# A change to a kernel

A Trainium2 kernel in Tile for eight cores. Each change is traced through the code before it is run; then its result is given, and at the end why.

## The inputs

From the reference program:

~~~python
kernel_name = 'mk_xattn_ffn_d1_seqx_r4_768578'
~~~

The reference program's inputs, by name, type and shape, before any split over the cores:

~~~text
x: bfloat16 [4, 512, 256]
ctx_1024: bfloat16 [4, 512, 256]
L0_xattn_Wq: bfloat16 [256, 256]
L0_xattn_bq: bfloat16 [256]
L0_xattn_Wk: bfloat16 [256, 256]
L0_xattn_bk: bfloat16 [256]
L0_xattn_Wv: bfloat16 [256, 256]
L0_xattn_bv: bfloat16 [256]
L0_xattn_Wo: bfloat16 [256, 256]
L0_xattn_bo: bfloat16 [256]
L0_ffn_norm_w: bfloat16 [256]
L0_ffn_wq: bfloat16 [256, 2048]
L0_ffn_keys: bfloat16 [8, 64, 2, 128]
L0_ffn_expert_down: bfloat16 [4096, 256]
L0_ffn_expert_up: bfloat16 [4096, 256]
~~~

## The kernel

This version passes the check below.

~~~python
import concourse.bass as bass
import concourse.tile as tile
from concourse import mybir
from concourse.masks import make_identity
dt = mybir.dt
A = mybir.AluOpType
AF = mybir.ActivationFunctionType
F32, F32R, BF16, F16, I32 = dt.float32, dt.float32r, dt.bfloat16, dt.float16, dt.int32
AX = mybir.AxisListType
EPS = 1e-5
SHIFT = 4.0
REC_MIN, REC_MAX = 1.0 / 60000, 20.0
SPLIT = (32, 0, 16, 0, 32, 0, 32, 16)
R8 = ("core_a", "core_b", "hbm")
def input_shard_spec():
    return {
        "x": (("core_a", "core_b"), "hbm", None),
        "ctx_1024": (("core_a", "core_b"), None, None),
        "L0_ffn_wq": (None, R8),
        "L0_ffn_keys": (R8, None, None, None),
        "L0_ffn_expert_down": (R8, None),
    }
def kernel(tc, ins, outs):
    nc = tc.nc
    with tc.sbuf_pool(name="cst", bufs=1) as cst, tc.sbuf_pool(name="wk", bufs=2) as wk, tc.psum_pool(
        name="ps", bufs=1
    ) as pp:
        with tc.manual_schedule():
            unsafe = body(tc, ins, outs, cst, wk, pp, False)
        with tc.If(unsafe > 0):
            with tc.manual_schedule():
                body(tc, ins, outs, cst, wk, pp, True)
def body(tc, ins, outs, cst, wk, pp, safe):
    nc = tc.nc
    V, S, G, T = nc.vector, nc.scalar, nc.gpsimd, nc.tensor
    x_in = ins["x"][0]
    c_in = ins["ctx_1024"][0]
    GROUPS = [list(range(8))]
    def sb(name, shape, d=BF16, tag=None):
        return cst.tile(shape, d, name=name, **({"tag": tag} if tag else {}))
    def pbig(name="big"):
        return pp.tile([128, 1024], F32, name=name, tag="big", bufs=2)
    def pone(d=F32, n=512):
        return pp.tile([128, n], d, name="one", tag="one", bufs=3)
    def pacc(name):
        return pp.tile([128, 512], F32, name=name, tag="acc", bufs=1)
    xs = sb("xs", [128, 2, 256])
    cs = sb("cs", [128, 4, 256])
    w_k, w_q, w_v, w_o = (sb(n, [128, 2, 256]) for n in ("w_k", "w_q", "w_v", "w_o"))
    rows = sb("rows", [4, 256])
    borow = sb("borow", [1, 256])
    nwb = sb("nwb", [128, 256])
    wq2 = sb("wq2", [128, 2, 256])
    keys = sb("keys", [64, 256])
    dn = sb("dn", [128, 4, 256])
    up = sb("up", [128, 32, 256])
    def ld(eng, t, src):
        eng.dma_start(out=t, in_=src)
    def wsrc(n):
        return ins[n].rearrange("(k p) n -> p k n", p=128)
    ld(nc.sync, xs[:], x_in.rearrange("(n p) d -> p n d", p=128))
    ld(nc.scalar, w_q[:], wsrc("L0_xattn_Wq"))
    ld(nc.sync, cs[:], c_in.rearrange("(n p) d -> p n d", p=128))
    ld(nc.sync, w_k[:], wsrc("L0_xattn_Wk"))
    for i, n in enumerate(("L0_xattn_bq", "L0_xattn_bk", "L0_xattn_bv", "L0_ffn_norm_w")):
        ld(nc.sync, rows[i : i + 1, :], ins[n][:].unsqueeze(0))
    ld(nc.sync, w_v[:], wsrc("L0_xattn_Wv"))
    ld(nc.sync, keys[:], ins["L0_ffn_keys"].rearrange("h n p d -> (h n) (p d)"))
    ld(nc.sync, wq2[:], wsrc("L0_ffn_wq"))
    ld(nc.sync, w_o[:], wsrc("L0_xattn_Wo"))
    ld(nc.sync, borow[:], ins["L0_xattn_bo"][:].unsqueeze(0))
    ld(nc.sync, dn[:], ins["L0_ffn_expert_down"].rearrange("(a b) d -> b a d", b=128))
    ld(nc.sync, nwb[:], ins["L0_ffn_norm_w"][:].unsqueeze(0).broadcast_to([128, 256]))
    usrc = ins["L0_ffn_expert_up"].rearrange("(j p) d -> p j d", j=32)
    def load_up():
        for i in range(2):
            ld(nc.scalar, up[:, 16 * i : 16 * i + 16, :], usrc[:, 16 * i : 16 * i + 16, :])
    zer = sb("zer", [128, 512], BF16)
    V.memset(zer[:], 0.0)
    idb = sb("idb", [128, 128], BF16)
    make_identity(nc, idb[:])
    mhalf = sb("mhalf", [128, 2], F32)
    V.memset(mhalf[:], -0.5)
    nshift = sb("nshift", [128, 1], F32)
    V.memset(nshift[:], -SHIFT)
    m0 = sb("m0", [128, 8], F32)
    V.memset(m0[:], 1.0)
    avg = sb("avg", [128, 128], BF16)
    V.memset(avg[:], -1.0 / 256)
    idf = sb("idf", [128, 128], F32)
    make_identity(nc, idf[:])
    def warm(k):
        ps = pone()
        for _ in range(k):
            T.matmul(ps[:], zer[:, 0:128], zer[:], start=True, stop=True)
    warm(4)
    xmv = sb("xmv", [128, 2, 2], F32)
    xve = sb("xve", [128, 2], F32)
    xrs = sb("xrs", [128, 2], F32)
    xT = sb("xT", [128, 2, 256])
    xps = pone(BF16, 1024)
    for n in range(2):
        for k in range(2):
            T.transpose(xps[:, 256 * k + 128 * n : 256 * k + 128 * n + 128], xs[:, n, 128 * k : 128 * k + 128], idb[:])
    for n in range(2):
        st = wk.tile([128, 6], F32, name="st")
        V.bn_stats(st[:], xs[:, n, :])
        V.bn_aggr(xmv[:, n, :], st[:])
        if n == 0:
            V.tensor_copy(xT[:].rearrange("p k t -> p (k t)"), xps[:, 0:512])
    V.tensor_scalar(xve[:], xmv[:, :, 1], EPS, None, A.add)
    G.tensor_tensor(xrs[:], xve[:], mhalf[:], A.pow)
    msk = sb("msk", [128, 8], F32)
    G.affine_select(out=m0[:], in_=m0[:], pattern=[[-16, 8]], compare_op=A.is_ge, fill=0.0, base=0, channel_multiplier=1)
    G.affine_select(out=msk[:], in_=m0[:], pattern=[[16, 8]], compare_op=A.is_ge, fill=0.0, base=15, channel_multiplier=-1)
    vaug = sb("vaug", [128, 4, 16, 17], F16)
    G.memset(vaug[:], 1.0)
    qp = pbig("qp")
    qp1 = pacc("qp1")
    for dst, lhs in (
        (qp[:, 0:256], [avg[:], avg[:]]),
        (qp[:, 256:512], [xT[:, k, 0:128] for k in range(2)]),
        (qp1[:, 0:256], [xT[:, k, 128:256] for k in range(2)]),
    ):
        for k in range(2):
            T.matmul(dst, lhs[k], w_q[:, k, :], start=(k == 0), stop=(k == 1))
    cT = sb("cT", [128, 2, 512], tag="ev0")
    for k in range(2):
        ps = pone(BF16, 1024)
        for n in range(4):
            T.transpose(ps[:, 128 * n : 128 * n + 128], cs[:, n, 128 * k : 128 * k + 128], idb[:])
        S.copy(cT[:, k, :], ps[:, 0:512])
    bcol = sb("bcol", [128, 2, 4], F32)
    bps = pone(BF16, 1024)
    for g in range(2):
        T.transpose(bps[:, 4 * g : 4 * g + 4], rows[:, 128 * g : 128 * g + 128], idb[:4, :4])
    kT = sb("kT", [128, 2, 512], F32R, tag="ev1")
    qbd = sb("qbd", [128, 2, 2, 8, 128], F32R, tag="sh4")
    qT = sb("qT", [128, 2, 128], F32)
    xsum = sb("xsum", [128, 2], F32)
    wmean = sb("wmean", [128, 256], F32)
    qrow = wk.tile([128, 2, 256], F32, name="qrow", tag="gs", bufs=3)
    def kproj(g):
        ps = pone()
        for k in range(2):
            T.matmul(ps[:], w_k[:, k, 128 * g : 128 * g + 128], cT[:, k, :], start=(k == 0), stop=(k == 1))
        S.activation(kT[:, g, :], ps[:], AF.Identity, bias=bcol[:, g, 1:2])
    V.tensor_scalar(xsum[:], xmv[:, :, 0], 256.0, None, A.mult)
    V.tensor_copy(wmean[:], qp[:, 0:256])
    def qnorm(n):
        V.scalar_tensor_tensor(
            qrow[:, n, :], wmean[:], xsum[:, n : n + 1], qp1[:, 0:256] if n else qp[:, 256:512], A.mult, A.add
        )
        V.tensor_scalar(qrow[:, n, :], qrow[:, n, :], xrs[:, n : n + 1], None, A.mult)
        ps = pone()
        for g in range(2):
            T.transpose(ps[:, 128 * g : 128 * g + 128], qrow[:, n, 128 * g : 128 * g + 128], idf[:])
        return ps
    qt0 = qnorm(0)
    V.tensor_copy(bcol[:], bps[:, 0:8].rearrange("p (g f) -> p g f", g=2))
    kproj(0)
    kproj(1)
    for g in range(2):
        for hf in range(2):
            V.scalar_tensor_tensor(
                qbd[:, 0, g, 4 * hf : 4 * hf + 4],
                qt0[:, 128 * g : 128 * g + 128].unsqueeze(1).broadcast_to([128, 4, 128]),
                bcol[:, g, 0:1],
                msk[:, 4 * hf : 4 * hf + 4].unsqueeze(2).broadcast_to([128, 4, 128]),
                A.add,
                A.mult,
            )
    def qbd1():
        qt1 = qnorm(1)
        for g in range(2):
            V.tensor_scalar(qT[:, g, :], qt1[:, 128 * g : 128 * g + 128], bcol[:, g, 0:1], None, A.add)
            G.tensor_tensor(
                qbd[:, 1, g],
                qT[:, g, :].unsqueeze(1).broadcast_to([128, 8, 128]),
                msk[:].unsqueeze(2).broadcast_to([128, 8, 128]),
                A.mult,
            )
    iop = sb("iop", [128, 128, 4], BF16)
    iok = sb("iok", [128, 64], I32)
    Ps = {}
    ops = {}
    def block(b):
        if safe:
            return
        n, g, kb = b // 8, b // 4 % 2, b % 4
        if b % 4 == 0:
            Ps[n, g] = wk.tile([128, 4, 8, 128], F16, name="P", bufs=4)
        ps = pbig()
        for hf in range(2):
            T.matmul(
                ps[:, 512 * hf : 512 * hf + 512],
                kT[:, g, 128 * kb : 128 * kb + 128],
                qbd[:, n, g, 4 * hf : 4 * hf + 4, :],
                start=True,
                stop=True,
            )
        S.activation(Ps[n, g][:, kb].rearrange("p h t -> p (h t)"), ps[:], AF.Exp, bias=nshift[:], scale=0.25)
    def rowmax_attention(n):
        ops[n] = pacc("ops")
        buf = wk.tile([128, 4096], F16, name="P", tag="P", bufs=4)
        idh, pq, pt = buf[:, 0:128], buf[:, 512:1024], buf[:, 1024:1536]
        V.tensor_copy(idh, idb[:])
        mx = wk.tile([128, 1], F32, name="mx")
        for hh in range(16):
            g, h = hh // 8, hh % 8
            ps = pbig()
            T.matmul(ps[:, 0:512], qbd[:, n, g, h, :], kT[:, g, :], start=True, stop=True)
            V.tensor_reduce(mx[:], ps[:, 0:512], AX.X, A.max)
            V.tensor_scalar(mx[:], mx[:], -0.25, None, A.mult)
            S.activation(pq, ps[:, 0:512], AF.Exp, bias=mx[:], scale=0.25)
            tp = pp.tile([128, 2048], F16, name="big", tag="big", bufs=2)
            for kb in range(4):
                T.transpose(tp[:, 128 * kb : 128 * kb + 128], pq[:, 128 * kb : 128 * kb + 128], idh)
            V.tensor_copy(pt, tp[:, 0:512])
            for kb in range(4):
                T.matmul(
                    ops[n][:, 17 * hh : 17 * hh + 17], pt[:, 128 * kb : 128 * kb + 128], vaug[:, kb, hh, :], start=(kb == 0), stop=(kb == 3)
                )
    def pv(n, g, h0=0, h1=8):
        if safe:
            if g == 1:
                rowmax_attention(n)
            return
        if n not in ops:
            ops[n] = pacc("ops")
        for h in range(h0, h1):
            hh = 8 * g + h
            for kb in range(4):
                T.matmul(ops[n][:, 17 * hh : 17 * hh + 17], Ps[n, g][:, kb, h, :], vaug[:, kb, hh, :], start=(kb == 0), stop=(kb == 3))
    def values(n):
        ps = pone()
        for k in range(2):
            T.matmul(ps[:, 0:256], cT[:, k, 128 * n : 128 * n + 128], w_v[:, k, :], start=(k == 0), stop=(k == 1))
        V.tensor_copy(vaug[:, n, :, 0:16], ps[:, 0:256].rearrange("p (h d) -> p h d", h=16))
    wqT = sb("wqT", [128, 2, 2, 128])
    kyT = sb("kyT", [128, 2, 64])
    wpay = sb("wpay", [128, 2, 256])
    ew = sb("ew", [128, 8, 2, 2, 2, 64], tag="sh7")
    def fold1():
        ps = pone(BF16, 1024)
        for p in range(2):
            for k in range(2):
                i = 2 * p + k
                T.transpose(ps[:, 128 * i : 128 * i + 128], wq2[:, k, 128 * p : 128 * p + 128], idb[:])
            T.transpose(ps[:, 512 + 64 * p : 576 + 64 * p], keys[:, 128 * p : 128 * p + 128], idb[:64, :64])
        V.tensor_copy(kyT[:].rearrange("d p n -> d (p n)"), ps[:, 512:640])
        V.tensor_copy(wqT[:].rearrange("d p k e -> d (p k e)"), ps[:, 0:512])
    def fold2():
        ps = pone()
        for k in range(2):
            for p in range(2):
                i = 2 * k + p
                T.matmul(ps[:, 64 * i : 64 * i + 64], wqT[:, p, k, :], kyT[:, p, :], start=True, stop=True)
        for k in range(2):
            sl = slice(128 * k, 128 * k + 128)
            V.tensor_scalar(wpay[:, 0, sl], ps[:, sl], bcol[:, k, 3:4], None, A.mult)
            V.scalar_tensor_tensor(wpay[:, 1, sl], ps[:, sl], bcol[:, k, 3:4], wpay[:, 0, sl], A.mult, A.subtract)
        dst = ew[:].rearrange("q r a k p n -> q r (a k p n)")
        src = wpay[:].rearrange("q a f -> q (a f)")
        with tc.collective(replica_groups=GROUPS, shared_outs=[dst], sems=1) as cc:
            (recv,) = cc.sems
            cc.remote_dma_broadcast_einops(dst, src, remote_sem=recv, repeat="R p f -> S p R f")
            cc.wait_inc(recv, 16, acquire=[dst])
    dpay = sb("dpay", [128, 2, 4, 128])
    ed = sb("ed", [128, 8, 2, 4, 128])
    def down1():
        ps = pone(BF16, 1024)
        for k in range(2):
            for a in range(4):
                i = 4 * k + a
                T.transpose(ps[:, 128 * i : 128 * i + 128], dn[:, a, 128 * k : 128 * k + 128], idb[:])
        return ps
    def down2(ps):
        V.tensor_copy(dpay[:].rearrange("d k j p -> d (k j p)"), ps[:])
        dst = ed[:].rearrange("q r k j p -> q r (k j p)")
        src = dpay[:].rearrange("q k j p -> q (k j p)")
        with tc.collective(replica_groups=GROUPS, shared_outs=[dst], sems=1) as cc:
            (recv,) = cc.sems
            cc.remote_dma_broadcast_einops(dst, src, remote_sem=recv, repeat="R p f -> S p R f")
            cc.wait_inc(recv, 16, acquire=[dst])
    wor = sb("wor", [128, 2, 257], F32R)
    wm = sb("wm", [128, 2], F32)
    xc = sb("xc", [128, 2, 256], F32)
    bvr = sb("bvr", [128, 2, 128])
    ones = sb("ones", [1, 128])
    V.memset(ones[:], 1.0)
    bb = sb("bb", [128, 256], F32)
    def bias(dst, start, stop, m=128):
        T.matmul(dst, ones[:, 0:m], borow[:], start=start, stop=False)
        for k in range(2):
            T.matmul(dst, bvr[:, k, 0:m], w_o[:, k, :], start=False, stop=stop and k == 1)
    def prep_o():
        G.tensor_copy(wor[:, :, 0:256], w_o[:])
        V.tensor_reduce(wm[:], w_o[:], AX.X, A.add)
        V.tensor_scalar(wor[:, :, 256], wm[:], 1.0 / 256, None, A.mult)
    xb = wk.tile([128, 2, 256], F32, name="xb", tag="gs", bufs=3)
    def center1():
        ps = pone()
        bias(ps[:, 0:256], True, True)
        V.tensor_copy(bb[:], ps[:, 0:256])
        for n in range(2):
            G.tensor_tensor(xb[:, n, :], xs[:, n, :], bb[:], A.add)
    def center2(n):
        st = wk.tile([128, 6], F32, name="st")
        V.bn_stats(st[:], xb[:, n, :])
        mv = wk.tile([128, 2], F32, name="mv")
        V.bn_aggr(mv[:], st[:])
        G.tensor_tensor(xc[:, n, :], xb[:, n, :], mv[:, 0:1].broadcast_to([128, 256]), A.subtract)
    xnTb = sb("xnTb", [128, 2, 256], BF16)
    yhT = sb("yhT", [128, 2, 2, 128])
    ylT = sb("ylT", [128, 2, 2, 128])
    comb = sb("comb", [128, 2], F32)
    wsc = sb("wsc", [128, 2], F32)
    s89 = sb("s89", [128, 2], F32)
    V.memset(s89[:], 8.0 / 9)
    for c in range(8):
        if SPLIT[c]:
            t0 = 32 * (c % 4)
            V.memset(s89[t0 : t0 + SPLIT[c], c // 4 : c // 4 + 1], 1.0)
    pqc = sb("pqc", [128, 32, 128])
    dcol = sb("dcol", [128, 8, 128])
    oT = sb("oT", [128, 2, 2, 128], F32R)
    pks = {}
    decs = {}
    recs = sb("recs", [128, 2, 16], F32)
    flag = sb("flag", [128, 4], F32)
    def range_check():
        V.tensor_reduce(flag[:, 0:1], recs[:].rearrange("p n h -> p (n h)"), AX.X, A.max)
        V.tensor_reduce(flag[:, 1:2], recs[:].rearrange("p n h -> p (n h)"), AX.X, A.min)
        V.tensor_scalar(flag[:, 2:3], flag[:, 0:1], REC_MAX, None, A.is_gt)
        V.scalar_tensor_tensor(flag[:, 3:4], flag[:, 1:2], REC_MIN, flag[:, 2:3], A.is_lt, A.add)
    def chain(n):
        ov = ops[n][:, 0:272].rearrange("p (h e) -> p h e", e=17)
        rec = recs[:, n, :]
        V.reciprocal(rec, ov[:, :, 16])
        o = wk.tile([128, 256], F32, name="o")
        V.tensor_tensor(
            o[:].rearrange("p (h d) -> p h d", h=16), ov[:, :, 0:16], rec.unsqueeze(2).broadcast_to([128, 16, 16]), A.mult
        )
        ps = pone()
        for k in range(2):
            T.transpose(ps[:, 128 * k : 128 * k + 128], o[:, 128 * k : 128 * k + 128], idf[:])
        yield
        cp = S.copy if n else V.tensor_copy
        cp(oT[:, n].rearrange("p k t -> p (k t)"), ps[:, 0:256])
        pa = pone()
        for k in range(2):
            T.matmul(pa[:, 0:257], oT[:, n, k, :], wor[:, k, :], start=(k == 0), stop=(k == 1))
        yield
        y = wk.tile([128, 256], F32, name="y")
        V.scalar_tensor_tensor(y[:], pa[:, 0:256], pa[:, 256:257], xc[:, n, :], A.subtract, A.add)
        pt = pone()
        for k in range(2):
            T.transpose(pt[:, 128 * k : 128 * k + 128], y[:, 128 * k : 128 * k + 128], idf[:])
        yield
        ptv = pt[:, 0:256].rearrange("p (k t) -> p k t", k=2)
        cp(yhT[:, n], ptv)
        V.tensor_tensor(ylT[:, n], ptv, yhT[:, n], A.subtract)
        pk = pks[n] = wk.tile([128, 16, 64], F32, name="pk")
        sps = []
        for p in range(2):
            sp = pone()
            sps.append(sp)
            i = 0
            for t, hl in ((yhT, 0), (yhT, 1), (ylT, 0)):
                for k in range(2):
                    T.matmul(sp[:], t[:, n, k, :], ew[:, :, hl, k, p, :], start=(i == 0), stop=(i == 5))
                    i += 1
            if p == 0:
                yield
        st = wk.tile([128, 6], F32, name="st")
        V.bn_stats(st[:], y[:])
        mv = wk.tile([128, 2], F32, name="mv")
        V.bn_aggr(mv[:], st[:])
        rs = wk.tile([128, 1], F32, name="rs")
        V.tensor_scalar(rs[:], mv[:, 1:2], 1.0 + EPS, EPS * EPS, A.mult, A.add)
        G.tensor_tensor(comb[:, n : n + 1], rs[:], mhalf[:, 0:1], A.pow)
        G.tensor_tensor(wsc[:, n : n + 1], comb[:, n : n + 1], s89[:, n : n + 1], A.mult)
        yn = wk.tile([128, 256], F32, name="yn", bufs=1)
        G.tensor_tensor(yn[:], y[:], comb[:, n : n + 1].broadcast_to([128, 256]), A.mult)
        yb = wk.tile([128, 256], BF16, name="yb")
        G.tensor_tensor(yb[:], yn[:], nwb[:], A.mult)
        yield
        for p in range(2):
            if p:
                yield
            V.scalar_tensor_tensor(
                pk[:, 8 * p : 8 * p + 8, :].bitcast(I32),
                sps[p][:].rearrange("p (a b) -> p a b", b=64).bitcast(I32),
                -64,
                iok[:].unsqueeze(1).broadcast_to([128, 8, 64]),
                A.bitwise_and,
                A.bitwise_or,
            )
        yield
        pt = pone(BF16, 1024)
        for k in range(2):
            T.transpose(pt[:, 128 * k : 128 * k + 128], yb[:, 128 * k : 128 * k + 128], idb[:])
        S.copy(xnTb[:, :, 128 * n : 128 * n + 128], pt[:, 0:256].rearrange("p (k t) -> p k t", k=2))
        yield
    dTs = {}
    def route(n):
        pk = pks[n]
        v = wk.tile([128, 16, 16], F32, name="v")
        def top16(dst, src, tmp, i0, cnt):
            for i in range(cnt):
                V.max(dst[:, i0 + i, 0:8], src[:, i0 + i, :])
            for i in range(cnt):
                V.match_replace(tmp[:, i, :], dst[:, i0 + i, 0:8], src[:, i0 + i, :], -3.0e38)
            for i in range(cnt):
                V.max(dst[:, i0 + i, 8:16], tmp[:, i, :])
        for i0 in range(0, 16, 2):
            if i0 % 4 == 0:
                pk2 = wk.tile([128, 4, 64], F32, name="pk2", bufs=1)
            top16(v, pk, pk2[:, i0 % 4 : i0 % 4 + 2, :], i0, 2)
            yield
        v1 = v[:, 0:8, :]
        v2 = v[:, 8:16, :]
        lb = wk.tile([128, 5, 8], F32, name="lb")
        i1 = wk.tile([128, 8, 16], I32, name="i1")
        i2 = wk.tile([128, 8, 16], I32, name="i2")
        c0 = wk.tile([128, 8], F32, name="c0")
        c1 = wk.tile([128, 8], F32, name="c1")
        c = wk.tile([128, 8], F32, name="c")
        u = wk.tile([128, 8, 16], F32, name="u")
        sm = wk.tile([128, 8, 62], F32, name="sm", bufs=1)
        ei = wk.tile([128, 8, 62], I32, name="ei", bufs=1)
        sp = wk.tile([128, 8, 62], F32, name="sp", bufs=1)
        sls = []
        off = 0
        for a0, na, nb in ((0, 2, 16), (2, 2, 5), (4, 4, 3), (8, 8, 1)):
            sls.append((slice(off, off + na * nb), a0, na, nb))
            off += na * nb
        def pairs(dst, x, y, g, op, eng=V):
            sl, a0, na, nb = sls[g]
            shp = [128, 8, na, nb]
            eng.tensor_tensor(
                dst[:, :, sl].rearrange("p h (a b) -> p h a b", a=na),
                x[:, :, a0 : a0 + na].unsqueeze(3).broadcast_to(shp),
                y[:, :, 0:nb].unsqueeze(2).broadcast_to(shp),
                op,
            )
        V.tensor_scalar(i1[:], v1.bitcast(I32), 63, 6, A.bitwise_and, A.logical_shift_left)
        V.tensor_scalar(i2[:], v2.bitcast(I32), 63, None, A.bitwise_and)
        for i, (a, b) in enumerate(((3, 3), (15, 0), (0, 15), (7, 1), (1, 7))):
            V.tensor_tensor(lb[:, i, :], v1[:, :, a], v2[:, :, b], A.add)
        pairs(ei, i1, i2, 0, A.add, G)
        pairs(ei, i1, i2, 3, A.bitwise_or)
        V.tensor_reduce(c0[:], lb[:].rearrange("p i h -> p h i"), AX.X, A.max)
        pairs(ei, i1, i2, 2, A.bitwise_or)
        V.tensor_scalar(c1[:], c0[:], 65.0 / 64, None, A.mult)
        pairs(ei, i1, i2, 1, A.bitwise_or)
        V.scalar_tensor_tensor(c[:], c0[:], 63.0 / 64, c1[:], A.mult, A.min)
        yield
        V.tensor_tensor(u[:], v1, c[:].unsqueeze(2).broadcast_to([128, 8, 16]), A.subtract)
        for g in (3, 2, 1, 0):
            pairs(sm, u, v2, g, A.add)
        yield
        w = wk.tile([128, 8, 16], F32, name="w")
        for hh in range(2):
            hs = slice(4 * hh, 4 * hh + 4)
            V.scalar_tensor_tensor(
                sp[:, hs, :].rearrange("p a b -> p (a b)").bitcast(I32),
                sm[:, hs, :].rearrange("p a b -> p (a b)").bitcast(I32),
                -4096,
                ei[:, hs, :].rearrange("p a b -> p (a b)"),
                A.bitwise_and,
                A.bitwise_or,
            )
        yield
        for h0 in (0, 4):
            sp2 = wk.tile([128, 4, 62], F32, name="sp2", bufs=1)
            top16(w, sp, sp2, h0, 4)
            yield
        dec = decs[n] = wk.tile([128, 3, 128], BF16, name="dec")
        di = wk.tile([128, 2, 128], I32, name="di", bufs=1)
        ws = wk.tile([128, 8, 16], F32, name="ws")
        wf = w[:].rearrange("p h k -> p (h k)")
        V.tensor_scalar(di[:, 0, :], wf.bitcast(I32), 127, None, A.bitwise_and)
        V.tensor_scalar(di[:, 1, :], wf.bitcast(I32), 0xF80, 7, A.bitwise_and, A.logical_shift_right)
        V.tensor_tensor(ws[:], w[:], c[:].unsqueeze(2).broadcast_to([128, 8, 16]), A.add)
        (S.copy if n else V.tensor_copy)(dec[:, 0:2, :], di[:])
        V.tensor_scalar(dec[:, 2, :], ws[:].rearrange("p h k -> p (h k)"), 0.0, wsc[:, n : n + 1], A.max, A.mult)
        ps = pone(BF16, 1024)
        dTs[n] = dT = wk.tile([128, 3, 128], BF16, name="dT")
        for i in (0, 1, 2):
            T.transpose(ps[:, 128 * i : 128 * i + 128], dec[:, i, :], idb[:])
        if n == 0:
            if not safe:
                range_check()
            else:
                V.memset(flag[:], 0.0)
        V.tensor_copy(dT[:].rearrange("p a b -> p (a b)"), ps[:, 0:384])
        yield
    gel = sb("gel", [128, 256, 32], BF16, tag="sh4")
    hid = sb("hid", [128, 256, 32], BF16, tag="sh7")
    def hidden(n):
        ts = slice(128 * n, 128 * n + 128)
        for j in range(0, 32, 8):
            ps = pbig("H")
            for i in range(8):
                for k in range(2):
                    T.matmul(
                        ps[:, 128 * i : 128 * i + 128], ed[:, (j + i) // 4, k, i % 4, :], xnTb[:, k, ts], start=(k == 0), stop=(k == 1)
                    )
            S.activation(gel[:, ts, j : j + 8].rearrange("p t j -> p j t"), ps[:].rearrange("p (j t) -> p j t", j=8), AF.Gelu)
            yield
    AB = {}
    def wrow(c, mul=G):
        n, ts = c // 4, slice(32 * (c % 4), 32 * (c % 4) + 32)
        Boh = wk.tile([128, 8, 32, 4], BF16, name="Boh", bufs=4)
        V.tensor_tensor(Boh[:], iop[:, 0:32, :].unsqueeze(1).broadcast_to([128, 8, 32, 4]), col(n, ts, 1, 32), A.is_equal)
        Bw = wk.tile([128, 8, 32, 4], BF16, name="Bw", bufs=4)
        mul.tensor_tensor(Bw[:], Boh[:], col(n, ts, 2, 32), A.mult)
        Aoh = wk.tile([128, 4096], BF16, name="Aoh", tag="P", bufs=4)
        gs = wk.tile([128, 32, 32], BF16, name="gs", bufs=3)
        AB[c] = (Aoh, Bw, gs)
    def col(n, ts, i, m):
        d = dTs[n][:, i, ts].rearrange("p (a b) -> p a b", b=4)
        return d.unsqueeze(2).broadcast_to([128, d.shape[1], m, 4])
    def acol(c, t):
        m = SPLIT[c]
        Aoh = AB[c][0]
        if t < m:
            return Aoh[:, 0 : 128 * m].rearrange("p (a q b) -> p a q b", q=128, b=4)[:, t // 4, :, t % 4]
        return Aoh[:, 128 * t : 128 * t + 128]
    def onehot_dve(c):
        n, t0, m = c // 4, 32 * (c % 4), SPLIT[c]
        V.tensor_tensor(
            AB[c][0][:, 0 : 128 * m].rearrange("p (a q b) -> p a q b", q=128, b=4),
            iop[:].unsqueeze(1).broadcast_to([128, m // 4, 128, 4]),
            col(n, slice(t0, t0 + m), 0, 128),
            A.is_equal,
        )
    def dcols(c, eng):
        n, t0 = c // 4, 32 * (c % 4)
        (eng.copy if eng is S else eng.tensor_copy)(dcol[0:32, c, :], decs[n][t0 : t0 + 32, 0, :])
    def onehot_act(c):
        d = dcol[:, c, :]
        for i in range(SPLIT[c], 32, 8):
            ps = pbig("pq")
            for f in range(2):
                t = i + 4 * f
                T.matmul(ps[:, 512 * f : 512 * f + 512], d, pqc[:, t : t + 4, :], start=True, stop=True)
            S.activation(AB[c][0][:, 128 * i : 128 * i + 1024], ps[:], AF.Derivative_Erf, scale=16.0)
            yield
    def gates(c):
        Bw, gs = AB[c][1:]
        gps = pbig("G")
        for t in range(32):
            T.matmul(gps[:, 32 * t : 32 * t + 32], acol(c, t), Bw[:, t // 4, :, t % 4], start=True, stop=True)
        S.copy(gs[:].rearrange("p t j -> p (t j)"), gps[:])
    def gates_last(c):
        Bw, gs = AB[c][1:]
        g1, g2 = pbig("G"), pbig("G")
        for h, gps in enumerate((g1, g2)):
            for i in range(16):
                t = 16 * h + i
                T.matmul(gps[:, 32 * i : 32 * i + 32], acol(c, t), Bw[:, t // 4, :, t % 4], start=True, stop=True)
        S.copy(gs[:, 0:16, :].rearrange("p t j -> p (t j)"), g1[:, 0:512])
        gmul(c, V, 0, 16)
        hs = slice(32 * c + 16, 32 * c + 32)
        V.tensor_tensor(hid[:, hs, :], g2[:, 0:512].rearrange("p (t j) -> p t j", j=32), gel[:, hs, :], A.mult)
    def gmul(c, mul, t0=0, m=32):
        hs = slice(32 * c + t0, 32 * c + t0 + m)
        mul.tensor_tensor(hid[:, hs, :], AB[c][2][:, t0 : t0 + m, :], gel[:, hs, :], A.mult)
    accs, everys, pos, fins = {}, {}, {}, {}
    cnt = sb("cnt", [1, 1], I32)
    poT = sb("poT", [128, 2, 128])
    def residual(n):
        acc = accs[n] = pone() if n else pacc("acc")
        T.matmul(acc[:, 0:256], idb[:], xs[:, n, :], start=True, stop=False)
        bias(acc[:, 0:256], False, False)
        for k in range(2):
            T.matmul(acc[:, 0:256], oT[:, n, k, :], wor[:, k, 0:256], start=False, stop=False)
    def experts(n):
        for j in range(32):
            T.matmul(accs[n][:, 0:256], hid[:, 128 * n : 128 * n + 128, j], up[:, j, :], start=False, stop=(j == 31))
            if j % 8 == 7:
                yield
    def experts_t(n, a, m, eng):
        po = pos[n] = pos.get(n) or pacc("po")
        cp = eng.copy if eng is S else eng.tensor_copy
        for k in range(2):
            for j in range(32):
                T.matmul(
                    po[:, 128 * k + a : 128 * k + a + m],
                    up[:, j, 128 * k : 128 * k + 128],
                    hid[:, 128 * n + a : 128 * n + a + m, j],
                    start=(j == 0),
                    stop=(j == 31),
                )
        cp(poT[:, :, a : a + m], po[:, 0:256].rearrange("p (k t) -> p k t", k=2)[:, :, a : a + m])
    def add_t(n, a, m):
        for k in range(2):
            T.matmul(accs[n][a : a + m, 128 * k : 128 * k + 128], poT[:, k, a : a + m], idb[:], start=False, stop=(k == 1))
    def finish(n, eng, a=0, m=128):
        w = 256 if n else 257
        if a == 0:
            fins[n] = wk.tile([128, w], BF16, name=f"fin{n}", bufs=1)
        fin = fins[n][a : a + m]
        cp = eng.copy if eng is S else eng.tensor_copy
        cp(fin[:, 0:256], accs[n][a : a + m, 0:256])
        if n == 0:
            cp(fin[:, 256:257], flag[:, 3:4])
        if a == 0:
            everys[n] = sb(f"every{n}", [128, 8, w], tag=f"ev{n}")
        every = everys[n][a : a + m]
        with tc.collective(replica_groups=GROUPS, shared_outs=[every], sems=1) as cc:
            (recv,) = cc.sems
            cc.remote_dma_broadcast_einops(every, fin, remote_sem=recv, repeat="R p f -> S p R f")
            cc.wait_inc(recv, 16, acquire=[every])
        dst = outs[0].rearrange("b s d -> (b s) d").rearrange("(r n p) d -> n p r d", r=8, n=2)
        nc.sync.dma_start(out=dst[n][a : a + m], in_=every[:, :, 0:256])
    def count_flags():
        G.memset(flag[:, 1:2], 1.0)
        V.tensor_reduce(flag[:, 0:1], everys[0][:, :, 256], AX.X, A.max)
        ps = pone()
        T.matmul(ps[0:1, 0:1], flag[:, 0:1], flag[:, 1:2], start=True, stop=True)
        V.tensor_copy(cnt[:], ps[0:1, 0:1])
    def adv(g, k=1):
        for _ in range(k):
            next(g, None)
    G.iota(iop[:], [[1, 128], [0, 4]], base=0, channel_multiplier=0, allow_small_or_imprecise_dtypes=True)
    G.iota(iok[:], [[1, 64]], base=0, channel_multiplier=0)
    G.tensor_copy(bvr[:], bcol[:, :, 2:3].broadcast_to([128, 2, 128]))
    block(0)
    block(1)
    block(2)
    qbd1()
    block(3)
    values(0)
    values(1)
    block(4)
    values(2)
    values(3)
    block(5)
    fold1()
    block(6)
    center1()
    fold2()
    block(7)
    pv(0, 0)
    block(8)
    prep_o()
    center2(0)
    pv(0, 1)
    block(9)
    dps = down1()
    c0, c1 = chain(0), chain(1)
    adv(c0)
    down2(dps)
    center2(1)
    block(10)
    adv(c0)
    block(11)
    adv(c0)
    block(12)
    adv(c0)
    block(13)
    adv(c0)
    block(14)
    r0, r1 = route(0), route(1)
    h0, h1 = hidden(0), hidden(1)
    adv(c0)
    adv(r0, 2)
    pv(1, 0)
    block(15)
    adv(c0)
    load_up()
    adv(c0)
    adv(r0, 4)
    pv(1, 1)
    G.memset(dcol[:], 0.0)
    G.memset(dcol[32:33], 1.0)
    G.tensor_copy(pqc[:], idb[:, 0:32].unsqueeze(2).broadcast_to([128, 32, 128]))
    G.iota(pqc[32:33], [[0, 32], [-1, 128]], base=0, channel_multiplier=0, allow_small_or_imprecise_dtypes=True)
    adv(c1)
    adv(r0, 1)
    adv(c1)
    adv(h0)
    adv(r0, 1)
    adv(c1)
    adv(h0)
    adv(r0, 1)
    adv(c1)
    adv(h0)
    adv(c1)
    adv(r0, 1)
    adv(h0)
    adv(r0, 1)
    adv(c1)
    adv(r0, 1)
    adv(c1)
    adv(c1)
    adv(h1, 4)
    adv(r0, 100)
    a1, a2, a3, a5, a7 = (onehot_act(c) for c in (1, 2, 3, 5, 7))
    dcols(1, S)
    wrow(0)
    wrow(1)
    dcols(2, G)
    dcols(3, G)
    adv(a1, 9)
    onehot_dve(0)
    wrow(2)
    onehot_dve(2)
    wrow(3)
    gates(0)
    gmul(0, G)
    adv(a2, 1)
    gates(1)
    adv(a2, 9)
    gmul(1, G)
    adv(r1, 4)
    adv(a3, 2)
    gates(2)
    adv(a3, 9)
    gmul(2, G)
    gates(3)
    residual(0)
    residual(1)
    x0 = experts(0)
    adv(r1, 7)
    gmul(3, V)
    adv(x0, 3)
    adv(r1, 100)
    dcols(5, S)
    dcols(7, G)
    wrow(4)
    wrow(5)
    onehot_dve(4)
    adv(a5, 9)
    adv(x0, 9)
    finish(0, S)
    wrow(6)
    gates(4)
    onehot_dve(6)
    wrow(7, V)
    gmul(4, G)
    adv(a7, 1)
    gates(5)
    adv(a7, 9)
    onehot_dve(7)
    gmul(5, V)
    warm(2)
    gates(6)
    gmul(6, V)
    warm(1)
    gates_last(7)
    warm(1)
    experts_t(1, 0, 64, S)
    add_t(1, 0, 64)
    finish(1, S, 0, 64)
    experts_t(1, 64, 64, V)
    add_t(1, 64, 64)
    finish(1, V, 64, 64)
    if safe:
        return None
    count_flags()
    return nc.values_load(cnt[:], min_val=0, max_val=256)
~~~

## The check

Each version is built for the chip and then run in the instruction-level simulator with its race detector on. The run must end, and the outputs must be finite and agree with the reference within bounds. A version can fail by a data race, a semaphore race, a deadlock, NaN or inf, wrong values, a read of memory that it has not written, or a refusal by the build. The simulator fills memory that was never written with NaN and refuses most reads of bytes that still belong to an earlier tile. Tile gives a tile its slot at its first write; tiles of one tag take their slots in the order in which the code first writes them, while other ready work may be reordered; a deadlock over slots is found when the kernel is built. The race detector takes semaphore waits and drains, with what follows from them, as order. Queue order serves between TensorE's matmuls and transposes, except in the row-tile case below; on another engine it does not order a compute instruction's write after an earlier compute instruction's read, whatever the distance. It also counts as data races, when nothing orders them, two engines on one PSUM bank and 32-partition quadrant, reads included; two matmuls from different row tiles of one tiling mode into one bank and quadrant; and two Pool instructions in which different Q7 cores both read or both write the same 16 partitions, the cores being counted from each operand's start partition. A wait on an engine's compute instruction covers its earlier compute instructions. Most reads of SBUF or PSUM bytes last written under another tensor's name are refused, padding included.

## Change 1, to the kernel above

~~~diff
--- before.py
+++ after.py
@@ -359,7 +359,7 @@
             T.transpose(pt[:, 128 * k : 128 * k + 128], y[:, 128 * k : 128 * k + 128], idf[:])
         yield
         ptv = pt[:, 0:256].rearrange("p (k t) -> p k t", k=2)
-        cp(yhT[:, n], ptv)
+        V.tensor_copy(yhT[:, n], ptv)
         V.tensor_tensor(ylT[:, n], ptv, yhT[:, n], A.subtract)
         pk = pks[n] = wk.tile([128, 16, 64], F32, name="pk")
         sps = []
@@ -449,7 +449,7 @@
         V.tensor_scalar(i2[:], v2.bitcast(I32), 63, None, A.bitwise_and)
         for i, (a, b) in enumerate(((3, 3), (15, 0), (0, 15), (7, 1), (1, 7))):
             V.tensor_tensor(lb[:, i, :], v1[:, :, a], v2[:, :, b], A.add)
-        pairs(ei, i1, i2, 0, A.add, G)
+        pairs(ei, i1, i2, 0, A.add, V if n else G)
         pairs(ei, i1, i2, 3, A.bitwise_or)
         V.tensor_reduce(c0[:], lb[:].rearrange("p i h -> p h i"), AX.X, A.max)
         pairs(ei, i1, i2, 2, A.bitwise_or)
@@ -675,18 +675,20 @@
     load_up()
     adv(c0)
     adv(r0, 4)
+    warm(3)
     pv(1, 1)
     G.memset(dcol[:], 0.0)
     G.memset(dcol[32:33], 1.0)
     G.tensor_copy(pqc[:], idb[:, 0:32].unsqueeze(2).broadcast_to([128, 32, 128]))
     G.iota(pqc[32:33], [[0, 32], [-1, 128]], base=0, channel_multiplier=0, allow_small_or_imprecise_dtypes=True)
+    warm(2)
     adv(c1)
     adv(r0, 1)
+    warm(1)
     adv(c1)
     adv(h0)
     adv(r0, 1)
     adv(c1)
-    adv(h0)
     adv(r0, 1)
     adv(c1)
     adv(h0)
@@ -698,8 +700,10 @@
     adv(r0, 1)
     adv(c1)
     adv(c1)
-    adv(h1, 4)
+    adv(h0)
+    adv(h1, 2)
     adv(r0, 100)
+    adv(h1, 2)
     a1, a2, a3, a5, a7 = (onehot_act(c) for c in (1, 2, 3, 5, 7))
     dcols(1, S)
     wrow(0)
@@ -736,24 +740,22 @@
     wrow(5)
     onehot_dve(4)
     adv(a5, 9)
+    wrow(6, V)
+    wrow(7)
+    adv(a7, 1)
+    gates(4)
     adv(x0, 9)
-    finish(0, S)
-    wrow(6)
-    gates(4)
     onehot_dve(6)
-    wrow(7, V)
     gmul(4, G)
-    adv(a7, 1)
     gates(5)
     adv(a7, 9)
+    finish(0, S)
     onehot_dve(7)
     gmul(5, V)
     warm(2)
     gates(6)
     gmul(6, V)
-    warm(1)
     gates_last(7)
-    warm(1)
     experts_t(1, 0, 64, S)
     add_t(1, 0, 64)
     finish(1, S, 0, 64)
~~~

### Trace

1. The diff, hunk by hunk.
- `chain`: `cp(yhT[:, n], ptv)` becomes `V.tensor_copy`. For n = 1 the reader of `pt` (PSUM tag "one") moves from ScalarE to VectorE.
- `route`: for n = 1, `pairs(ei, i1, i2, 0, A.add, ...)` moves from Pool to VectorE and writes `ei[:, :, 0:32]`.
- `warm(3)`, `warm(2)` and `warm(1)` are added, each taking one "one" bank. One `adv(h0)` is dropped and later put back.
- `adv(h1, 4)` becomes `adv(h1, 2)`, `adv(r0, 100)`, `adv(h1, 2)` (tag "big", `gel`).
- Tail: `wrow(6, V)`, `wrow(7)` and `adv(a7, 1)` now precede `gates(4)`. `finish(0, S)` moves after `adv(a7, 9)`. Two `warm(1)` calls go. Among the tags touched: "P", "Boh", "Bw", "gs", "big", "acc".

2. The `yhT` copy. VectorE reads fp32 PSUM and writes bf16 to SBUF, which is legal. The next line, `V.tensor_tensor(ylT[:, n], ptv, yhT[:, n], A.subtract)`, has one PSUM input and one SBUF input, so the limit of one PSUM tensor is kept. It reads bytes that VectorE has just written; the Trainium skill (VectorE perf modes) says that a same-engine read-after-write needs a semaphore. These are tile accesses outside any critical section, so the dependency is tracked and gets its wait. For n = 0 the line already compiled to the same instruction. Bank sharing between ScalarE and VectorE on `pt` is reduced, not added.

3. The integer add on VectorE. `i1` is (bits & 63) << 6, at most 4032; `i2` is at most 63. The sum is at most 4095. The engine converts integers to fp32 and is exact below 2^24, so the int32 written back is exact. Group 0 has `na, nb` = 2, 16, which is 32 columns; both inputs are broadcast views of `[128, 8, 2, 16]`. The values match those from Pool.

4. What waits leave with the Pool add? Formerly VectorE's read of `ei` in the `sp` step waited for Pool's add, and so also for the earlier `gmul(2, G)`. `ei` is now written and read by VectorE alone, so no data path there needs Pool. The results of `gmul(2, G)`, in `hid` tokens 64 to 95, are read by `experts(0)` matmuls, which carry their own dependency on that tile.
Is `dcols(7, G)`, which reads `decs[1][96:128]` with cores 0 and 1, now unordered after `gmul(2, G)`, where cores 6 and 7 read partitions 96 to 127? `dcols(7, G)` waits for `S.copy(dec[:, 0:2, :], di[:])`, which waits for VectorE's `di`. No printed line on that path waits for `gmul(2, G)` any longer. The same shape stands, untouched, in `wrow(1)` followed by `dcols(2, G)`: Pool's `Bw` multiply on 128 partitions, then a Pool copy reading partitions 64 to 95, with no data dependency between them. `G.memset(dcol[32:33], 1.0)` followed by the `pqc` copy is a third such pair, on writes. The detector counts such pairs when nothing orders them, so the builder likely orders these itself; no printed line says so. The new pair is of the same kind as those accepted ones, and stays as a residual risk.

5. "one" has 3 banks. At `warm(3)`, `c0` has been advanced 8 times: after `down1`, blocks 10, 11, 12 and 13, then three more. The generator has 8 yields (`ps`, `pa`, `pt`, `sps[0]`, after `yb`, first pack, second pack, `xnTb`). So all its banks are dead. `dps` was read in `down2`. Live count is 0, and `warm` takes 1. At `warm(2)` it is again 0. At `warm(1)`, `c1` holds `ps` (its first yield), so 2 are live. `warm` writes the whole bank with `start=True`, reads the initialised `zer`, and has no reader, so its bank frees after its matmuls.

6. Generator counts. `c1` still receives 8 advances. `h0` needs 4: two remain in the interleaving after the first (three in all), and the new `adv(h0)` makes the fourth. `h1` gets 2 + 2 = 4, covering j = 0, 8, 16, 24. All come before `gmul(0, G)`, the first reader of `gel`. `h1` reads `xnTb[:, :, 128:256]`, written in the eighth step of `c1`, which precedes `adv(h1, 2)`. `gel` shares "sh4" with `qbd`, whose last reader is block 15, or `pv(1, 1)` in the safe body; both precede the first `adv(h0)`.

7. `adv(r0, 100)` between two halves of `h1`: route's end takes a "one" bank, and `c1`'s banks are finished by then. `hidden` uses "big", where each tile is evacuated by its own `S.activation`. No bank is held across the yield.

8. Tail, tag "P", 4 slots. First writes now come in the order Aoh4 (`onehot_dve(4)`), Aoh5 (`a5`), Aoh7 (`adv(a7, 1)`), Aoh6 (`onehot_dve(6)`). Before it was 4, 5, 6, 7. Does the call order 6, 7 matter? Slots are given at first write, so no. The four former holders are Aoh0 to Aoh3, last read by `gates(0)` to `gates(3)`, all earlier on TensorE. Aoh7 therefore finds its slot released without waiting on later work. Four tiles fit in four slots.

9. `Bw`: tiles 4, 5, 6, 7 are now all live before `gates(4)`. `bufs=4` holds exactly four; `Bw` 0 to 3 were last read in `gates(0)` to `gates(3)`. `Boh` tiles die at their own multiply. `wrow(6, V)` multiplies on VectorE, bf16 in SBUF, legal. `wrow(7)` multiplies on Pool, SBUF only. `dTs[1]` was completed by `adv(r1, 100)`.

10. `adv(a7, 1)`: `SPLIT[7]` = 16, so i = 16 and i = 24 are the two trips. The first writes `Aoh` columns 2048 to 3071; `adv(a7, 9)` writes 3072 to 4095; `onehot_dve(7)` writes 0 to 2047. All precede `gates_last(7)`. `dcol[:, 7]` comes from `dcols(7, G)` earlier. On "big", pq7 is read by its activation, then G4 is taken: at most two are live.

11. `gs`, 3 slots: gs4 is read by `gmul(4, G)`, gs5 by `gmul(5, V)`, both soon after; no cycle.

12. `finish(0, S)` moved. `accs[0]` is the sole "acc" bank; the next "acc" tile is `po` in `experts_t(1, 0, 64, S)`, still after it. `adv(x0, 9)` runs j through 31 before it. `flag[:, 3:4]` was set by `range_check` in `route(0)`, and `count_flags` overwrites only columns 0 and 1 later. The collectives keep their order: `finish(0)`, then the two halves of `finish(1)`. `accs[1]` holds one "one" bank, and the remaining `warm(2)` and `warm(1)` fit beside it.

13. Weighing. Every slot count closes, every generator completes, and all new operands are legal. The riskiest new access is Aoh7's first write ahead of Aoh6's, closed by `gates(3)` having run before and by slots going by first write. The only open doubt is the Pool pair of step 4, which would be a data race. The forecast is a pass.

Verdict before the run: it passes the check (chance of passing: 84 in 100).

### Result

The version was refused by the build.

~~~text
AssertionError: integer add on dt.int32: both inputs are broadcast or strided along the free dim; the exact integer add streams one of them contiguously — copy one to a contiguous tile first
~~~

## Trying a fix

The message refuses an exact add on dt.int32 whose two inputs are both broadcast. The line is `pairs(ei, i1, i2, 0, A.add, V if n else G)`: for n = 1 the change sends to VectorE the only `pairs` call that adds int32 tiles. `pairs` views `i1` with `unsqueeze(3)` and `i2` with `unsqueeze(2)`, both broadcast to [128, 8, 2, 16], so neither streams contiguously. Step 3 checked the values, not this form. Pool took the same views. A repair that keeps the call on VectorE can give it an accepted operation with equal results. `i1` is a multiple of 64 and `i2` is at most 63, so no bit overlaps and `A.bitwise_or` equals the sum. Groups 1, 2 and 3 already do this on VectorE. A contiguous copy would cost another tile. The add in `pairs(sm, u, v2, g, A.add)` is F32 and needs nothing.

~~~diff
--- before.py
+++ after.py
@@ -450,5 +450,5 @@
         for i, (a, b) in enumerate(((3, 3), (15, 0), (0, 15), (7, 1), (1, 7))):
             V.tensor_tensor(lb[:, i, :], v1[:, :, a], v2[:, :, b], A.add)
-        pairs(ei, i1, i2, 0, A.add, V if n else G)
+        pairs(ei, i1, i2, 0, A.bitwise_or if n else A.add, V if n else G)
         pairs(ei, i1, i2, 3, A.bitwise_or)
         V.tensor_reduce(c0[:], lb[:].rearrange("p i h -> p h i"), AX.X, A.max)
~~~

For n = 1 VectorE now runs the operation that groups 1 to 3 already use, on the same tiles and dtype, and n = 0 keeps its accepted Pool add. The patch adds no tile and no slot. The refusal came before any simulation, so it may hide a second fault: the Pool pairs of step 4 or the tail's reordered first writes on tags "P" and "big". Their slot counts close, and like Pool pairs already pass, so a pass is likelier. Chance of passing: 77 in 100.

The patched version was refused by the build.

~~~text
(Matmult: I-474)Source Kernel "test_kernel:timed_kernel"File "kernel.py",line 353 [INTERNAL_ERROR] [NCC_IXCG864] ISA check failed - Please open a support ticket at https:/issues/new. You may also be able to obtain more information using the 'XLA_IR_DEBUG' and 'XLA_HLO_DEBUG' environment variables.
~~~

### A second try, on top of the first

The first fault is gone: the new message concerns a Matmult and names no integer add; the refusal had hidden it. By the diff's numbering, line 353 is likely `T.matmul(pa[:, 0:257], oT[:, n, k, :], wor[:, k, :], ...)`, an F32R product of 257 columns, an odd count, with the k = 1 row of `wor` starting at byte 1028. The message names no field. That line is unchanged, but `warm(1)` now puts BF16 matmuls directly in front of it, where the n = 1 transposes of `o` in F32 stood. A repair has to give the line its former predecessor, with the warming kept one step earlier, and likely an even form too: 258 columns, the last a written copy of the mean column.

~~~diff
--- before.py
+++ after.py
@@ -284,5 +284,5 @@
             cc.remote_dma_broadcast_einops(dst, src, remote_sem=recv, repeat="R p f -> S p R f")
             cc.wait_inc(recv, 16, acquire=[dst])
-    wor = sb("wor", [128, 2, 257], F32R)
+    wor = sb("wor", [128, 2, 258], F32R)
     wm = sb("wm", [128, 2], F32)
     xc = sb("xc", [128, 2, 256], F32)
@@ -298,5 +298,5 @@
         G.tensor_copy(wor[:, :, 0:256], w_o[:])
         V.tensor_reduce(wm[:], w_o[:], AX.X, A.add)
-        V.tensor_scalar(wor[:, :, 256], wm[:], 1.0 / 256, None, A.mult)
+        V.tensor_scalar(wor[:, :, 256:258], wm[:].unsqueeze(2).broadcast_to([128, 2, 2]), 1.0 / 256, None, A.mult)
     xb = wk.tile([128, 2, 256], F32, name="xb", tag="gs", bufs=3)
     def center1():
@@ -351,5 +351,5 @@
         pa = pone()
         for k in range(2):
-            T.matmul(pa[:, 0:257], oT[:, n, k, :], wor[:, k, :], start=(k == 0), stop=(k == 1))
+            T.matmul(pa[:, 0:258], oT[:, n, k, :], wor[:, k, :], start=(k == 0), stop=(k == 1))
         yield
         y = wk.tile([128, 256], F32, name="y")
@@ -683,7 +683,7 @@
     G.iota(pqc[32:33], [[0, 32], [-1, 128]], base=0, channel_multiplier=0, allow_small_or_imprecise_dtypes=True)
     warm(2)
+    warm(1)
     adv(c1)
     adv(r0, 1)
-    warm(1)
     adv(c1)
     adv(h0)
~~~

The matmul again follows the F32 transposes, and its count and row start are even, so both suspected causes are removed. Column 257 is written before it is read and nothing uses its product; 258 columns fit one bank, and `wor` grows by 8 bytes per partition before padding. The moved `warm(1)` takes a free bank. The message names no rule, so the cause rests on inference, and the simulator may still report the Pool pair of step 4. Chance of passing: 66 in 100.

The patched version passed the check.

The patched version passed in the simulator and was not run on a chip. That confirms the OR; the second patch moved `warm(1)` and widened `wor` together, so neither of the two is proven alone, and "A repair has to give the line its former predecessor" is unproven: the message states no rule. The second try writes of "BF16 matmuls" in front of the line, but `warm(1)` issues a single one. The OR cures the integer fault with no added order. `warm(1)` no longer stands between the first two `c1` steps, the only part given up.

## Why change 1 failed

The builder's own message gives the deciding rule: its exact integer add on int32 streams one input contiguously, so it refuses two broadcast inputs. The same add with the same shapes was accepted while it ran on Pool, where the Trainium skill gives a native exact add for one 32-bit integer dtype.

The second refusal came from the ISA check on a Matmult and states no rule. That its line is the F32R product of 257 columns is a likely reading. Neither the odd count nor the BF16 matmul of `warm(1)` in front of it is shown to be the cause. The kernel before the change passed with the same 257 columns, so the odd count alone does not explain the refusal. The run shows only that the version with `warm(1)` moved and `wor` widened builds and passes.

On a chip. The build refuses this version, so no program exists and nothing reaches a chip.

The trace in hindsight. Step 3 visited the right line and went wrong: "The engine converts integers to fp32 and is exact below 2^24, so the int32 written back is exact." It bounded the values correctly and noted "both inputs are broadcast views", then assumed that the builder emits a plain elementwise add for that dtype on VectorE. The Trainium skill does describe fp32 arithmetic there, while the message speaks of an exact integer add with its own operand rule, and the message decides the build.

The printed hint was in `route`: groups 3, 2 and 1 run on VectorE with `A.bitwise_or`, and only group 0 used `A.add`, on Pool. The `sm` adds on VectorE take fp32 inputs and are no precedent.

Step 13's "all new operands are legal" falls with step 3. The Pool pair left open in step 4 remains in the patched version, which passed, so no race was reported there. Step 12 is wrong that a `warm(1)` remains beside `accs[1]`: the diff drops both tail calls, as step 1 says, and only `warm(2)` is left there; the slot conclusion is unaffected.

Step 5 weighed the added `warm` calls by their banks. The second refusal does not show whether one of them had a part in it.

To carry over. When an int32 add moves from Pool to VectorE, check whether both inputs are broadcast or strided along the free dim, since the builder's exact integer add needs one contiguous; value bounds below 2^24 do not settle that.
